# A change to a kernel

A Trainium2 kernel in raw Bass. Each change is traced through the code before it is run; then its result is given, and at the end why.

## The inputs

From the reference program:

~~~python
kernel_name = 'mk_gps_d1_gnn_r32_99d6c5'
~~~

The reference program's inputs, by name, type and shape:

~~~text
x: float32 [3125, 256]
src: int32 [53125]
dst: int32 [53125]
L0_gnn_W: float32 [256, 256]
L0_gnn_a_src: float32 [8, 32]
L0_gnn_a_dst: float32 [8, 32]
L0_mix_Wqkv: float32 [768, 256]
L0_mix_bqkv: float32 [768]
L0_mix_Wproj: float32 [256, 256]
L0_mix_bproj: float32 [256]
L0_mix_temperature: float32 [1, 8, 1, 1]
L0_ffn_W1: float32 [256, 1024]
L0_ffn_b1: float32 [1024]
L0_ffn_Wg: float32 [1024, 8]
L0_ffn_bg: float32 [8]
L0_ffn_Wd: float32 [8, 1024, 256]
L0_ffn_bd: float32 [8, 256]
~~~

## The kernel

This version passes the check below. Parts that the changes do not touch are left out, as marked.

~~~python
import concourse.bass as bass
from concourse import mybir
from contextlib import ExitStack
F32, BF16, I32 = mybir.dt.float32, mybir.dt.bfloat16, mybir.dt.int32
ALU, ACT, AX = mybir.AluOpType, mybir.ActivationFunctionType, mybir.AxisListType
ds = bass.ds
N, C, H, D = 3125, 256, 8, 32
P, T = 125, 25
E = 2 * 25000 + N
EP = 128
ET = -(-E // EP)
SLOTS = 8
SETS = ET // SLOTS
XW = C + H
ROW = 3 * XW
NACC = N + EP
HID, NE = 1024, 8
# ... lines 18 to 20 left out
FD = 17
KW = FD * D
KROW = KW + D + 2
LN_EPS = 1e-5
SCALE = float(D) ** 0.25
PRE = 8
class Stage:
    def __init__(self, sem, pre=PRE):
        self.sem, self.pre = sem, pre
    def done(self, n):
        return n + (1 + self.pre)
    def ago(self, n, depth):
        return n + (1 + self.pre - depth)
def build(nc, x, src, dst, dst0, W, a_src, WqkvT, bqkv, WprojT, bproj, temp, W1, b1, Wg, bg, Wd, bd, out,
          table, hidden, order):
    with ExitStack() as ctx:
        def sb(name, shape, dt=F32):
            return ctx.enter_context(nc.sbuf_tensor(name, shape, dt))
        def bank(name):
            return ctx.enter_context(nc.psum_tensor(name, [128, 512], F32))
        def region(*alternatives):
            found, most = [], 0
            for tensors in alternatives:
                with ExitStack() as st:
                    size = 0
                    for name, shape, dt in tensors:
                        found.append(st.enter_context(nc.sbuf_tensor(name, shape, dt)))
                        n = 2 if dt == BF16 else 4
                        for s in shape[1:]:
                            n *= s
                        size += -(-n // 32) * 32
                most = max(most, size)
            sb(f"region_{found[0].name}", [128, most // 4])
            return found
        def over(a, parts, off, dims):
            return bass.AP(a.tensor, a.offset + off, [[a.ap[0][0], parts], *dims])
        def at(a, t, lo=0, hi=None):
            hi = a.shape[-1] if hi is None else hi
            return a[:, ds(t, 1), lo:hi].rearrange("p o c -> p (o c)")
        ident = sb("ident", [128, 128])
# ... lines 61 to 63 left out
        bqkv_bc = sb("bqkv_bc", [P, 3 * C])
        bproj_bc = sb("bproj_bc", [P, C])
# ... lines 66 to 72 stand in the diff
        dloc_tile = sb("dloc_tile", [128, ET])
        span = sb("span", [128, 1])
# ... lines 75 to 85 stand in the diff
        normeps = sb("normeps", [P, 2 * H])
        Mpair = sb("Mpair", [128, 2, 4, 128])
        Mdiag = sb("Mdiag", [128, 2, 128])
        Mlin = sb("Mlin", [128, 2, 128])
        Mgram = sb("Mgram", [128, 2, 128])
        ksum = sb("ksum", [128, 2])
        vsum = sb("vsum", [128, 2])
# ... lines 93 to 103 left out
        pay = sb("pay", [P, T, 2], I32)
        slot_i = sb("slot_i", [P, T], I32)
        order_sb = sb("order_sb", [128, ST, 2], I32)
        experts_i = sb("experts_i", [1, ST], I32)
        raw_all, kkx0, qkv, ss, ss2, nrm, rcp, rn, mixo = region(
# ... lines 109 to 112 left out
        (tb_all, acc, wsum, hp, h0, h1, hT, dxn, dxs,
         lg_all, ex, r_a, r_b, r_c, r_d, r_e, r_f, r_g, r_h, ev32, hs0, hs1, hs2, hs3) = region(
            [("tb_all", [P, T, ROW], BF16)],
            [("acc", [128, 2, NACC], F32), ("wsum", [24, NACC], F32)],
            [("hp", [P, 2, HID], F32), ("h0", [P, HID], F32), ("h1", [P, HID], F32), ("hT", [128, 8, P], F32),
             ("dxn", [P, 2, C], F32), ("dxs", [128, 2, 2, P], F32),
             ("lg_all", [P, T, NE], F32), ("ex", [P, T, NE], F32), ("r_a", [P, T, NE], F32), ("r_b", [P, T, NE], F32),
# ... lines 120 to 148 stand in the diff
        s128i = sb("s128i", [1, ST], I32)
        rexp = sb("rexp", [1, ST])
# ... lines 151 to 154 left out
        B = [bank(f"bank{i}") for i in range(8)]
# ... lines 156 to 159 left out
        def sem(name):
            names.append(name)
            return ctx.enter_context(nc.semaphore(name))
        stages = []
        def stage(name, pre=PRE):
            s = Stage(sem(name), pre)
            stages.append(s)
# ... lines 167 to 174 stand in the diff
        hs_in = [sem(f"hs_in{b}") for b in range(4)]
        out_done = [sem(f"out_done{b}") for b in range(4)]
        dve_chain, pool_chain, kx_ready, kx_turned, r_shifted, r_chosen, r_counts = (sem(s) for s in (
            "dve_chain", "pool_chain", "kx_ready", "kx_turned", "r_shifted", "r_chosen", "r_counts"))
        consts, routed = sem("consts"), sem("routed")
        waited = {k: sem(f"waited_{k}") for k in ("act", "dve", "pool", "pe")}
        (a_xn, a_tr, a_xs, a_xnT, a_mm, a_raw, a_y, a_hi, a_r1, a_mid, a_lo) = (stage(s) for s in (
            "a_xn", "a_tr", "a_xs", "a_xnT", "a_mm", "a_raw", "a_y", "a_hi", "a_r1", "a_mid", "a_lo"))
# ... lines 183 to 194 stand in the diff
        (e_ix, e_tr, e_e0, e_e1, e_mm, e_t1, e_o, e_scd) = (stage(s) for s in (
            "e_ix", "e_tr", "e_e0", "e_e1", "e_mm", "e_t1", "e_o", "e_scd"))
        stats_v, stats_s, big_v, big_s, big_p = (sem(s) for s in ("stats_v", "stats_s", "big_v", "big_s", "big_p"))
        def pairs(e, body):
            with e.Fori(0, T // 2) as i:
                body(i * 2, 0, i)
                body(i * 2 + 1, 1, i)
            body(T - 1, 0, T // 2)
        def skewed(e, front, back):
            front(0, 0, 0)
            with e.Fori(0, T // 2) as i:
                front(i * 2 + 1, 1, i)
                back(i * 2, 0, i)
                front(i * 2 + 2, 0, i + 1)
                back(i * 2 + 1, 1, i)
            back(T - 1, 0, T // 2)
        def pipeline(e, count, unroll, *bodies):
            lead = max(l for _, l in bodies)
            def step(n, j, i):
                for body, l in bodies:
                    body(n + l, (j + l) % unroll, i + (j + l) // unroll)
            def edge(n):
                for body, l in bodies:
                    if 0 <= n + l < count:
                        body(n + l, (n + l) % unroll, (n + l) // unroll)
            for n in range(-lead, 0):
                edge(n)
            rounds = (count - lead) // unroll
            with e.Fori(0, rounds) as i:
                for j in range(unroll):
                    step(i * unroll + j, j, i)
            for n in range(rounds * unroll, count):
                edge(n)
        def beside_q(body):
            def shifted(t, b, i):
                body(t + T, (T + b) % 2, i + (T + b) // 2)
            return shifted
# ... lines 232 to 240 left out
        def _(sp):
# ... lines 242 to 265 left out
            for c in range(5):
                sp.dma_start(mixo[:, 5 * c:5 * c + 5, :],
                             hidden[5 * c * P:5 * (c + 1) * P, HID:HROW].rearrange("(t p) c -> p t c", p=P)).then_inc(xb_in, 16)
            sp.wait_ge(k_mm.sem, k_mm.done(T - 1))
            sp.dma_start(W1_sb[:, :, :], W1.rearrange("(k p) n -> p k n", p=128)).then_inc(late_in, 16)
            sp.dma_start(b1_bc[:, :], row_bc(b1, HID, P)).then_inc(late_in, 16)
# ... lines 272 to 278 stand in the diff
                sp.wait_ge(c_x1.sem, c_x1.done(t))
                sp.dma_start(hidden[ds(t * P, P), HID:HROW], at(mixo, t)).then_inc(x1_out, 16)
            pairs(sp, x1_store)
            def h_store(t, b, i):
                sp.wait_ge(d_ge.sem, d_ge.done(t * 2 + 1))
                sp.dma_start(hidden[ds(t * P, P), 0:HID], hb[b][:, :]).then_inc(h_dma, 16)
                sp.wait_ge(h_dma, t * 16 + 16)
                sp.sem_inc(d_hout.sem, 1)
# ... lines 287 to 293 stand in the diff
                sp.sem_inc(e_scd.sem, 1)
            pipeline(sp, ST, 4, (out_stored, 0))
        @block.gpsimd
        def _(pool):
            n = [0]
            def link(ins):
                n[0] += 1
                ins.then_inc(pool_chain, 1)
                pool.wait_ge(pool_chain, n[0])
            def gate():
                pool.sem_inc(waited["pool"], 1)
            link(pool.memset(ident[:, :], 0.0))
            link(pool.affine_select(out=ident[:, :], in_=ident[:, :], compare_op=ALU.not_equal, fill=1.0, base=0,
                                    pattern=[[-1, 128]], channel_multiplier=1))
# ... lines 308 to 313 left out
            link(pool.iota(pay[:, :, 0:1], pattern=[[P, T], [1, 1]], base=0, channel_multiplier=1))
# ... lines 315 to 329 stand in the diff
            link(pool.memset(empty[:, :], 0))
# ... lines 331 to 355 left out
            def gather(u, b, i):
# ... lines 357 to 361 left out
                for j in range(SLOTS):
                    pool.indirect_dma_start(out=rows[:, b, j, :], out_offset=None, in_=table,
                                            in_offset=bass.IndirectOffsetOnAxis(ap=iidx[:, b, j:j + 1], axis=0)
                                            ).then_inc(rows_in[b], 16)
            pipeline(pool, SETS, 2, (gather, 0))
            def regather(u, b, i):
# ... lines 368 to 372 left out
                for j in range(SLOTS):
                    pool.indirect_dma_start(out=rows[:, b, j, :], out_offset=None, in_=table,
                                            in_offset=bass.IndirectOffsetOnAxis(ap=iidx[:, b, j:j + 1], axis=0)
                                            ).then_inc(redo_in[b], 16)
            pool.wait_ge(big_v, 5)
            with if_spread(pool):
                pool.wait_ge(g_mm.sem, g_mm.done(SETS - 1))
# ... lines 380 to 395 stand in the diff
            pool.wait_ge(routed, 2)
            def fetch(s, b, i):
# ... lines 398 to 403 left out
                pool.indirect_dma_start(out=hsb[b][:, :], out_offset=None, in_=hidden,
                                        in_offset=bass.IndirectOffsetOnAxis(ap=ix[:, b:b + 1], axis=0),
# ... lines 406 to 414 left out
        def _(act):
            def gate():
                act.sem_inc(waited["act"], 1)
# ... lines 418 to 424 left out
            def raw(t, b, i):
                act.wait_ge(a_mm.sem, a_mm.done(t))
                gate()
                act.activation(at(raw_all, t), B[4 + b][0:P, 0:XW], ACT.Copy).then_inc(a_raw.sem, 1)
# ... lines 429 to 442 stand in the diff
                act.activation(kxs[:, b, :, :], xnT_all[:, :, ds(t * P, P)], ACT.Copy).then_inc(k_xs.sem, 1)
            def k_norm(t, b, i):
                act.wait_ge(k_qkv.sem, k_qkv.done(t))
                act.wait_ge(k_ss.sem, k_ss.ago(t, 1))
                act.activation(sq[:, :], qkv[:, b, 0:2 * C], ACT.Square).then_inc(k_sq.sem, 1)
                act.wait_ge(k_mx.sem, k_mx.done(t))
                act.wait_ge(k_rc.sem, k_rc.ago(t, 1))
                act.activation(nrm[:, :], ss2[:, :], ACT.Sqrt).then_inc(k_nrm.sem, 1)
            def k_keep(t, b, i):
                act.wait_ge(k_kn.sem, k_kn.done(t))
# ... lines 453 to 478 stand in the diff
                act.wait_ge(d_tr.sem, d_tr.done(t))
                act.wait_ge(d_mm.sem, d_mm.ago(t * 2, 3))
                act.activation(dxs[:, b, :, :], over(B[2][:, :], 128, 0, [[P, 2], [1, P]]), ACT.Copy).then_inc(d_xs.sem, 1)
# ... lines 482 to 501 left out
        def _(dve):
            n = [0]
            def link(ins):
                n[0] += 1
                ins.then_inc(dve_chain, 1)
                dve.wait_ge(dve_chain, n[0])
            def gate():
                dve.sem_inc(waited["dve"], 1)
# ... lines 510 to 551 left out
            link(dve.tensor_tensor(w1[:, :, :], w0, wp[0], ALU.subtract))
# ... lines 553 to 568 stand in the diff
            dve.memset(wsum[:, :], 0.0).then_inc(big_v, 1)
            dve.wait_ge(big_v, 4)
            def g_onehot(u, b, i):
# ... lines 572 to 575 left out
            def g_add(u, b, i):
# ... lines 577 to 605 left out
            def k_features(t, b, i):
                dve.wait_ge(k_nrm.sem, k_nrm.done(t))
                dve.reciprocal(rcp[:, :], nrm[:, :]).then_inc(k_rc.sem, 1)
                dve.wait_ge(k_rc.sem, k_rc.done(t))
                dve.tensor_tensor(rn[:, :], rcp[:, :], normfac[:, :], ALU.mult).then_inc(k_rn.sem, 1)
# ... lines 611 to 622 stand in the diff
                dve.wait_ge(k_acc.sem, k_acc.ago(t, 2))
                dve.tensor_tensor(over(kkx[b][:, :, :], P, 0, [[KROW, H], [D, FD], [1, D]]),
                                  over(kd[:, :, :], P, 0, [[48, H], [0, FD], [1, D]]),
# ... lines 626 to 672 stand in the diff
                dve.tensor_scalar(nn[:, :, :], over(B[4][:, :], 128, 2 * P, [[P, 2], [1, P]]), SCALE ** 4, None,
                                  ALU.add).then_inc(q_nn.sem, 1)
                dve.wait_ge(q_nn.sem, q_nn.done(t))
# ... lines 676 to 682 stand in the diff
                                                   rnn[:, g, :], ALU.add, ALU.mult)
                ins.then_inc(q_yev.sem, 1)
            def q_residual(t, b, i):
# ... lines 686 to 693 stand in the diff
                dve.wait_ge(r_mm.sem, r_mm.ago(m, 4))
                dve.tensor_scalar(onehot[:, 0, j, :], iota_bf[:, :], dloc_tile[:, ds(m, 1)], None, ALU.is_equal).then_inc(r_oh.sem, 1)
# ... lines 696 to 704 left out
            with if_spread(dve):
                dve.memset(acc[:, :, :], 0.0)
                dve.memset(wsum[:, :], 0.0).then_inc(big_v, 1)
                dve.wait_ge(big_v, 8)
# ... lines 709 to 734 stand in the diff
                                  ALU.mult, ALU.add).then_inc(d_xn.sem, 1)
# ... lines 736 to 804 left out
        def _(pe):
# ... lines 806 to 838 left out
            def k_front(t, b, i):
                pe.wait_ge(k_xs.sem, k_xs.done(t))
                pe.wait_ge(k_qkv.sem, k_qkv.ago(t, 1))
                for k in range(2):
                    pe.matmul(B[2][0:P, :], kxs[:, b, k, :], WqkvT_sb[:, k, 0:512], start=(k == 0), stop=(k == 1))
# ... lines 844 to 855 stand in the diff
                pe.wait_ge(k_kc.sem, k_kc.done(t))
# ... lines 857 to 866 left out
                for g in range(2):
                    kn = kc[:, b, 128 * g:128 * g + 128]
                    pe.matmul(B[6][:, 132 + 129 * g:132 + 129 * g + 128], kn, kn, start=False, stop=False, skip_group_check=True)
# ... lines 870 to 908 stand in the diff
                        pe.matmul(over(B[4][:, :], 128, 2 * P, [[1, 2 * P]]), blockones[:, :], over(TQ[:, :, :], 128, 0, [[1, 2 * P]]),
                                  start=True, stop=True).then_inc(q_nr.sem, 1)
# ... lines 911 to 924 stand in the diff
                    pe.wait_ge(redo_in[j // SLOTS], i * (16 * SLOTS) + 16 * SLOTS)
# ... lines 926 to 932 left out
                pe.matmul(psG[j % 2][0:24, 2 * EP:3 * EP], rows[:, j // SLOTS, j % SLOTS, 3 * C:ROW],
                          onehot[:, 0, j % 4, :], start=True, stop=True).then_inc(r_mm.sem, 1)
# ... lines 935 to 953 stand in the diff
                pe.wait_ge(d_xn.sem, d_xn.done(t))
# ... lines 955 to 1028 left out
    args.append(nc.dram_tensor("order", (ST * 128, 2), _mybir.dt.int32, kind="Internal").ap())
# ... lines 1030 to 1032 left out
~~~

## The check

Each version is built for the chip and then run in the instruction-level simulator with its race detector on. The run must end, and the outputs must be finite and agree with the reference within bounds. A version can fail by a data race, a semaphore race, a deadlock, NaN or inf, wrong values, a read of memory that it has not written, or a refusal by the build. The simulator fills memory that was never written with NaN and refuses most reads of bytes that still belong to an earlier tile.

## Change 1, to the kernel above

~~~diff
--- before.py
+++ after.py
@@ -66,7 +66,6 @@
         Wg_sb = sb("Wg_sb", [128, 8, NE])
         bg_bc = sb("bg_bc", [P, NE])
         temp_bc = sb("temp_bc", [P, H])
-        identx = sb("identx", [128, 4, 48])
         iota_bf = sb("iota_bf", [128, 128], BF16)
         src_sb = sb("src_sb", [128, ET], I32)
         dloc_set = sb("dloc_set", [128, ET])
@@ -75,11 +74,11 @@
         span_all = sb("span_all", [128, 1])
         span_i = sb("span_i", [128, 1], I32)
         base_row = sb("base_row", [1, ET], I32)
-        headsel = sb("headsel", [24, 2, 128])
+        partsum = sb("partsum", [24, NE])
         rtri = sb("rtri", [P, P])
         rones = sb("rones", [P, P])
-        pay_st = sb("pay_st", [P, 5, 2], I32)
-        slot_st = sb("slot_st", [P, 5], I32)
+        pay_st = sb("pay_st", [P, 2, 5, 2], I32)
+        slot_st = sb("slot_st", [P, 2, 5], I32)
         blockones = sb("blockones", [128, 128])
         headmask = sb("headmask", [128, 128])
         normfac = sb("normfac", [P, 2 * H])
@@ -120,29 +119,31 @@
              ("r_c", [P, NE, T], F32), ("r_d", [P, NE, T], F32), ("r_e", [P, T], F32), ("r_f", [P, NE], F32),
              ("r_g", [P, NE], I32), ("r_h", [P, NE], F32), ("ev32", [1, ST, NE], F32)],
             [(f"hs{b}", [128, HROW], F32) for b in range(4)])
-        (xnT_all, W1_sb, b1_bc, bd_bc) = region(
+        (xnT_all, W1_sb, b1_bc, bd_bc, TQ, nn, rnn, yT) = region(
             [("xnT_all", [128, 2, N], F32)],
-            [("W1_sb", [128, 2, HID], F32), ("b1_bc", [P, HID], F32), ("bd_bc", [128, NE * C], F32)])
+            [("W1_sb", [128, 2, HID], F32), ("b1_bc", [P, HID], F32), ("bd_bc", [128, NE * C], F32),
+             ("TQ", [128, 2, P], F32), ("nn", [128, 2, P], F32), ("rnn", [128, 2, P], F32), ("yT", [128, 2, P], F32)])
         (x_all, xn, xs, yw, y1, w1, waste, baseb, asrc_bc, wa_prod, iota_i, head_i, head_f,
-         qT_all, rows, kkx1, kd, kc, qn, sq, kxs,
-         qT_all2, rows2, F, sel, F0, TQ, nn, rnn, yT,
-         qT_all3, rows3, KV, KX, KL, KS,
-         Wd_sb, hsT, so, t1, ix, cs, crs, cg) = region(
-            [("x_all", [P, T, C], F32), ("xn", [P, 2, C], F32), ("xs", [128, 2, 2, P], F32), ("yw", [P, 2, C], F32),
-             ("y1", [P, 2, C], F32), ("w1", [P, T, H], F32), ("waste", [128, ET], I32), ("baseb", [128, ET], I32), ("asrc_bc", [128, C], F32),
-             ("wa_prod", [128, 2, C], F32), ("iota_i", [128, 128], I32), ("head_i", [24, 2, 128], I32),
-             ("head_f", [24, 2, 2, 128], F32)],
-            [("qT_all", [128, 2, N], F32), ("rows", [128, 2, SLOTS, ROW], BF16), ("kkx1", [P, H, KROW], F32),
-             ("kd", [P, H, 48], F32), ("kc", [P, 2, C], F32), ("qn", [P, C], F32),
+         q_all, rows, kkx1, kd, kc, sq, kxs,
+         q_all2, rows2, qq, F, qs, qd, qT, F0,
+         q_all3, rows3, KV, KL,
+         Wd_sb, hsT, so, t1, ix, c_acc, c_w, c_den, c_rcp, c_out) = region(
+            [("x_all", [P, T, C], F32), ("xn", [P, 2, C], F32), ("xs", [128, 2, 2, P], F32), ("yw", [P, 4, C], F32),
+             ("y1", [P, 4, C], F32), ("w1", [P, T, H], F32), ("waste", [128, ET], I32), ("baseb", [128, ET], I32), ("asrc_bc", [128, C], F32),
+             ("wa_prod", [128, 2, C], F32), ("iota_i", [128, 128], I32), ("head_i", [24, NE], I32),
+             ("head_f", [24, 2, NE], F32)],
+            [("q_all", [P, T, C], F32), ("rows", [128, 2, SLOTS, ROW], BF16), ("kkx1", [P, H, KROW], F32),
+             ("kd", [P, H, 48], F32), ("kc", [P, 2, C], F32),
              ("sq", [P, 2 * C], F32), ("kxs", [128, 2, 2, P], F32)],
-            [("qT_all2", [128, 2, N], F32), ("rows2", [128, 2, SLOTS, ROW], BF16), ("F", [128, H, 4, P], F32),
-             ("sel", [128, 4, 4, 128], F32), ("F0", [128, 2, 2, P], F32),
-             ("TQ", [128, 2, P], F32), ("nn", [128, 2, P], F32), ("rnn", [128, 2, P], F32), ("yT", [128, 2, P], F32)],
-            [("qT_all3", [128, 2, N], F32), ("rows3", [128, 2, SLOTS, ROW], BF16), ("KV", [128, FD, 64], F32),
-             ("KX", [128, 4, 128], F32), ("KL", [128, 2, 3, D], F32), ("KS", [128, 3, D], F32)],
+            [("q_all2", [P, T, C], F32), ("rows2", [128, 2, SLOTS, ROW], BF16), ("qq", [P, H, 16 * D], F32),
+             ("F", [128, 4, 4, P], F32), ("qs", [P, C], F32), ("qd", [P, H, 48], F32), ("qT", [128, 2, 2, P], F32),
+             ("F0", [128, 2, 2, P], F32)],
+            [("q_all3", [P, T, C], F32), ("rows3", [128, 2, SLOTS, ROW], BF16), ("KV", [128, 2, FD, D], F32),
+             ("KL", [128, 2, 3, D], F32)],
             [("Wd_sb", [128, 8, NE * C], F32), ("hsT", [128, 2, 2, 512], F32),
              ("so", [128, 2, C], F32), ("t1", [128, C], F32), ("ix", [128, 4], I32),
-             ("cs", [128, 2, P], F32), ("crs", [128, 2, P], F32), ("cg", [128, 2, P], F32)])
+             ("c_acc", [128, 2, 2, P], F32), ("c_w", [24, 2, P], F32), ("c_den", [P, 2, H], F32),
+             ("c_rcp", [P, 2, H], F32), ("c_out", [P, 2, C], F32)])
         iota8 = sb("iota8", [P, NE])
         iota8i = sb("iota8i", [P, NE], I32)
         s128 = sb("s128", [1, ST])
@@ -167,8 +168,9 @@
             return s
         x_in, w_in, e_in, c_in, late_in, wd_in = (sem(s) for s in
                                                  ("x_in", "w_in", "e_in", "c_in", "late_in", "wd_in"))
-        tab_out, x1_out, h_dma, empty_out, slot_out, order_in = (sem(s) for s in (
-            "tab_out", "x1_out", "h_dma", "empty_out", "slot_out", "order_in"))
+        tab_out, x1_out, h_dma, empty_out, order_in = (sem(s) for s in (
+            "tab_out", "x1_out", "h_dma", "empty_out", "order_in"))
+        slot_out = [sem("slot_out0"), sem("slot_out1")]
         rows_in = [sem("rows_in0"), sem("rows_in1")]
         redo_in = [sem("redo_in0"), sem("redo_in1")]
         xb_out, xb_in, xb_made, g_final = sem("xb_out"), sem("xb_in"), sem("xb_made"), sem("g_final")
@@ -183,12 +185,13 @@
         g_idx, g_oh, g_mm, g_acc = (stage(s) for s in ("g_idx", "g_oh", "g_mm", "g_acc"))
         r_idx, r_oh, r_acc = stage("r_idx"), stage("r_oh"), stage("r_acc")
         r_mm = stage("r_mm", 12)
-        (k_xs, k_mm, k_qkv, k_sq, k_ss, k_mx, k_nrm, k_rc, k_rn, k_kn, k_kkv, k_kc, k_acc, k_qt, k_qk) = (
+        (k_xs, k_mm, k_qkv, k_sq, k_ss, k_mx, k_nrm, k_rc, k_rn, k_kn, k_kkv, k_kc, k_acc) = (
             stage(s) for s in ("k_xs", "k_mm", "k_qkv", "k_sq", "k_ss", "k_mx", "k_nrm", "k_rc", "k_rn", "k_kn", "k_kkv",
-                               "k_kc", "k_acc", "k_qt", "k_qk"))
-        (q_s, q_f0, q_f, q_T, q_ym, q_tq, q_nr, q_nn, q_rn, q_yev, q_pm, q_mo) = (stage(s) for s in (
-            "q_s", "q_f0", "q_f", "q_T", "q_ym", "q_tq", "q_nr", "q_nn", "q_rn", "q_yev", "q_pm", "q_mo"))
-        (c_s, c_s1, c_rs, c_gt, c_tr, c_x1) = (stage(s) for s in ("c_s", "c_s1", "c_rs", "c_gt", "c_tr", "c_x1"))
+                               "k_kc", "k_acc"))
+        (q_qd, q_t, q_qq, q_s, q_qT, q_f0, q_f, q_p, q_T, q_tq, q_nr, q_nn, q_rn, q_yev, q_pm, q_mo) = (
+            stage(s) for s in ("q_qd", "q_t", "q_qq", "q_s", "q_qT", "q_f0", "q_f", "q_p", "q_T", "q_tq", "q_nr", "q_nn",
+                               "q_rn", "q_yev", "q_pm", "q_mo"))
+        (c_in1, c_mm, c_dn, c_rc, c_q, c_x1) = (stage(s) for s in ("c_in1", "c_mm", "c_dn", "c_rc", "c_q", "c_x1"))
         (d_xn, d_tr, d_xs, d_mm, d_hb, d_ge, d_hout, d_ht, d_e0, d_e1, d_lm, d_lg) = (stage(s) for s in (
             "d_xn", "d_tr", "d_xs", "d_mm", "d_hb", "d_ge", "d_hout", "d_ht", "d_e0", "d_e1", "d_lm", "d_lg"))
         p_idx = stage("p_idx")
@@ -272,7 +275,6 @@
             sp.dma_start(bd_bc[:, :], row_bc(bd, NE * C, 128)).then_inc(late_in, 16)
             sp.wait_ge(g_final, 1)
             sp.wait_ge(q_mo.sem, q_mo.done(T - 1))
-            sp.wait_ge(q_pm.sem, q_pm.done(T - 1))
             for e in range(NE):
                 sp.dma_start(Wd_sb[:, :, e * C:(e + 1) * C], Wd[e].rearrange("(k p) c -> p k c", p=128)).then_inc(wd_in, 16)
             def x1_store(t, b, i):
@@ -287,7 +289,8 @@
             pairs(sp, h_store)
             sp.wait_ge(x1_out, 16 * T)
             sp.wait_ge(tab_out, 16 * T)
-            sp.wait_ge(slot_out, 16 * T)
+            for b in range(2):
+                sp.wait_ge(slot_out[b], 80 * ((T // 5 + 1 - b) // 2))
             sp.dma_start(order_sb[:, :, :], order[0:ST * 128, :].rearrange("(s p) c -> p s c", p=128)).then_inc(order_in, 16)
             def out_stored(s, b, i):
                 sp.wait_ge(out_done[b], i * 16 + 16)
@@ -315,15 +318,13 @@
             link(pool.memset(headmask[:, :], 0.0))
             for hq in range(4):
                 link(pool.memset(headmask[D * hq:D * hq + D, D * hq:D * hq + D], 1.0))
-                link(pool.tensor_copy(identx[:, hq, 0:D], ident[:, D * hq:D * hq + D]))
-                link(pool.tensor_copy(identx[:, hq, D:48], ident[:, D * hq:D * hq + 16]))
             link(pool.tensor_copy(blockones[:, :], headmask[:, :]))
-            link(pool.iota(head_i[:, :, :], pattern=[[4, 2], [1, 4], [0, D]], base=0, channel_multiplier=-1))
-            link(pool.tensor_copy(head_f[:, 0, :, :], head_i[:, :, :]))
-            link(pool.tensor_scalar(headsel[:, :, :], head_f[:, 0, :, :], 0.0, None, ALU.is_equal))
+            link(pool.iota(head_i[:, :], pattern=[[1, NE]], base=0, channel_multiplier=-1))
+            link(pool.tensor_copy(head_f[:, 0, :], head_i[:, :]))
+            link(pool.tensor_scalar(partsum[:, :], head_f[:, 0, :], 0.0, None, ALU.is_equal))
             for s in (1, 2):
-                link(pool.tensor_scalar(head_f[:, 1, :, :], head_f[:, 0, :, :], -8.0 * s, None, ALU.is_equal))
-                link(pool.tensor_tensor(headsel[:, :, :], headsel[:, :, :], head_f[:, 1, :, :], ALU.add))
+                link(pool.tensor_scalar(head_f[:, 1, :], head_f[:, 0, :], -8.0 * s, None, ALU.is_equal))
+                link(pool.tensor_tensor(partsum[:, :], partsum[:, :], head_f[:, 1, :], ALU.add))
             link(pool.memset(rones[:, :], 1.0))
             link(pool.affine_select(out=rtri[:, :], in_=rones[:, :], compare_op=ALU.is_gt, fill=0.0, base=0,
                                     pattern=[[1, P]], channel_multiplier=-1))
@@ -380,16 +381,21 @@
                 pipeline(pool, SETS, 2, (regather, 0))
             pool.wait_ge(empty_out, 16)
             pool.wait_ge(routed, 1)
-            with pool.Fori(0, T // 5) as i:
-                pool.tensor_copy(slot_st[:, :], slot_i[:, ds(i * 5, 5)])
-                pool.tensor_copy(pay_st[:, :, :], pay[:, ds(i * 5, 5), :]).then_inc(p_idx.sem, 1)
-                pool.wait_ge(p_idx.sem, p_idx.done(i))
+            def place(n, b, i):
+                if isinstance(n, int) and n < 2:
+                    pass
+                else:
+                    pool.wait_ge(slot_out[b], i * 80)
+                gate()
+                pool.tensor_copy(slot_st[:, b, :], slot_i[:, ds(n * 5, 5)])
+                pool.tensor_copy(pay_st[:, b, :, :], pay[:, ds(n * 5, 5), :]).then_inc(p_idx.sem, 1)
+                pool.wait_ge(p_idx.sem, p_idx.done(n))
                 gate()
                 for j in range(5):
-                    pool.indirect_dma_start(out=order, out_offset=bass.IndirectOffsetOnAxis(ap=slot_st[:, j:j + 1], axis=0),
-                                            in_=pay_st[:, j, :], in_offset=None).then_inc(slot_out, 16)
-                pool.wait_ge(slot_out, i * 80 + 80)
-                gate()
+                    pool.indirect_dma_start(out=order, out_offset=bass.IndirectOffsetOnAxis(ap=slot_st[:, b, j:j + 1], axis=0),
+                                            in_=pay_st[:, b, j, :], in_offset=None).then_inc(slot_out[b], 16)
+            for n in range(T // 5):
+                place(n, n % 2, n // 2)
             pool.wait_ge(order_in, 16)
             pool.wait_ge(d_hout.sem, d_hout.done(T - 1))
             pool.wait_ge(x1_out, 16 * T)
@@ -429,14 +435,15 @@
             skewed(act, keep, raw)
             act.wait_ge(big_v, 3)
             act.activation(raw_all[:, :, C:XW], raw_all[:, :, C:XW], ACT.Exp).then_inc(big_s, 1)
-            def parts(t, b, i):
+            def part_hi(t, b, i):
                 act.wait_ge(a_y.sem, a_y.done(t))
                 gate()
                 act.activation(at(tb_all, t, 0, C), yw[:, b, :], ACT.Copy).then_inc(a_hi.sem, 1)
+            def part_mid(t, b, i):
                 act.wait_ge(a_r1.sem, a_r1.done(t))
                 gate()
                 act.activation(at(tb_all, t, C, 2 * C), y1[:, b, :], ACT.Copy).then_inc(a_mid.sem, 1)
-            pairs(act, parts)
+            pipeline(act, T, 4, (part_hi, 1), (part_mid, 0))
             def k_stage(t, b, i):
                 act.wait_ge(k_mm.sem, k_mm.ago(t, 2))
                 gate()
@@ -453,26 +460,41 @@
                 act.wait_ge(k_acc.sem, k_acc.ago(t, 2))
                 act.activation(kkx[b][:, :, KW:KW + D], kd[:, :, 0:D], ACT.Copy)
                 act.activation(over(kc[:, b, :], P, 0, [[D, H], [1, D]]), kd[:, :, 0:D], ACT.Copy).then_inc(k_kc.sem, 1)
-                act.wait_ge(k_qt.sem, k_qt.done(t))
-                gate()
-                act.activation(qT_all[:, :, ds(t * P, P)], over(B[7][:, :], 128, 0, [[P, 2], [1, P]]),
-                               ACT.Copy).then_inc(k_qk.sem, 1)
             act.wait_ge(tab_out, 16 * T)
             act.wait_ge(xb_out, 80)
             act.wait_ge(a_xnT.sem, a_xnT.done(T - 1))
             pipeline(act, T, 2, (k_stage, 3), (k_norm, 1), (k_keep, 1))
             act.wait_ge(big_v, 7)
-            def q_square(t, b, i):
-                act.wait_ge(q_ym.sem, q_ym.ago(t, 2))
-                gate()
-                act.activation(F0[:, b, :, :], qT_all[:, :, ds(t * P, P)], ACT.Square).then_inc(q_f0.sem, 1)
-            def q_pairs(t, b, i):
-                act.wait_ge(q_ym.sem, q_ym.ago(t, 1))
-                for h in range(H):
+            def q_copy(t, b, i):
+                act.wait_ge(q_t.sem, q_t.ago(t, 1))
+                act.wait_ge(q_qq.sem, q_qq.ago(t * 2, 1))
+                gate()
+                act.activation(qd[:, :, 0:D], over(at(q_all, t), P, 0, [[D, H], [1, D]]), ACT.Copy)
+                act.activation(qd[:, :, D:48], over(at(q_all, t), P, 0, [[D, H], [1, 16]]), ACT.Copy)
+                act.activation(qs[:, :], at(q_all, t), ACT.Copy).then_inc(q_qd.sem, 1)
+            def q_turned(t, b, i):
+                act.wait_ge(q_t.sem, q_t.done(t))
+                act.wait_ge(q_p.sem, q_p.ago(t * 8, 9))
+                act.wait_ge(q_tq.sem, q_tq.ago(t, 2))
+                act.activation(qT[:, b, :, :], over(B[7][:, :], 128, 0, [[P, 2], [1, P]]), ACT.Copy).then_inc(q_qT.sem, 1)
+                act.activation(F0[:, b, :, :], over(B[7][:, :], 128, 0, [[P, 2], [1, P]]), ACT.Square).then_inc(q_f0.sem, 1)
+            def q_pairs(h):
+                def evacuate(t, b, i):
                     act.wait_ge(q_s.sem, q_s.done(t * 8 + h))
-                    act.activation(F[:, h, :, :], over(B[2 + h % 2][:, :], 128, 0, [[P, 4], [1, P]]),
-                                   ACT.Square).then_inc(q_f.sem, 1)
-            pipeline(act, T, 2, (q_square, 1), (q_pairs, 0))
+                    act.wait_ge(q_p.sem, q_p.ago(t * 8 + h, 4))
+                    act.activation(F[:, h % 4, :, :], over(B[2 + h % 2][:, :], 128, 0, [[P, 4], [1, P]]),
+                                   ACT.Copy).then_inc(q_f.sem, 1)
+                return evacuate
+            pipeline(act, T, 2, *[(q_pairs(h), 0) for h in range(5)], (q_copy, 2), *[(q_pairs(h), 0) for h in range(5, 7)],
+                     (q_turned, 1), (q_pairs(7), 0))
+            act.wait_ge(g_final, 1)
+            act.wait_ge(q_mo.sem, q_mo.done(T - 1))
+            def c_stage(t, b, i):
+                act.wait_ge(c_mm.sem, c_mm.ago(t, 2))
+                gate()
+                act.activation(c_w[:, b, :], wsum[:, ds(t * P, P)], ACT.Copy)
+                act.activation(c_acc[:, b, :, :], acc[:, :, ds(t * P, P)], ACT.Copy).then_inc(c_in1.sem, 1)
+            pipeline(act, T, 2, (c_stage, 0))
             act.wait_ge(stats_v, 2)
             act.activation(rstd[:, :], var[:, :], ACT.Sqrt).then_inc(stats_s, 1)
             def d_keep(t, b, i):
@@ -553,16 +575,20 @@
             link(dve.tensor_copy(wp[1], w1[:, :, :]))
             link(dve.tensor_tensor(wp[2], w1[:, :, :], wp[1], ALU.subtract))
             def weigh(t, b, i):
-                dve.wait_ge(a_lo.sem, a_lo.ago(t, 2))
+                dve.wait_ge(a_hi.sem, a_hi.ago(t, 4))
+                dve.wait_ge(a_r1.sem, a_r1.ago(t, 4))
                 dve.tensor_tensor(over(yw[:, b, :], P, 0, [[D, H], [1, D]]),
                                   over(at(raw_all, t), P, 0, [[D, H], [1, D]]),
                                   over(at(raw_all, t), P, C, [[1, H], [0, D]]), ALU.mult).then_inc(a_y.sem, 1)
+            def rest(t, b, i):
                 dve.wait_ge(a_hi.sem, a_hi.done(t))
+                dve.wait_ge(a_lo.sem, a_lo.ago(t, 4))
                 dve.tensor_tensor(y1[:, b, :], yw[:, b, :], at(tb_all, t, 0, C), ALU.subtract).then_inc(a_r1.sem, 1)
+            def low(t, b, i):
                 dve.wait_ge(a_mid.sem, a_mid.done(t))
                 dve.tensor_tensor(at(tb_all, t, 2 * C, 3 * C), y1[:, b, :], at(tb_all, t, C, 2 * C),
                                   ALU.subtract).then_inc(a_lo.sem, 1)
-            pairs(dve, weigh)
+            pipeline(dve, T, 4, (weigh, 3), (rest, 2), (low, 0))
             dve.wait_ge(tab_out, 16 * T)
             dve.wait_ge(consts, 1)
             dve.memset(acc[:, :, :], 0.0)
@@ -611,12 +637,11 @@
                 dve.wait_ge(k_rn.sem, k_rn.done(t))
                 dve.wait_ge(k_kkv.sem, k_kkv.ago(t, 1))
                 dve.wait_ge(k_kc.sem, k_kc.ago(t, 1))
-                dve.wait_ge(k_qt.sem, k_qt.ago(t, 1))
                 k_rnb = over(rn[:, :], P, H, [[1, H], [0, D]])
                 dve.tensor_tensor(kd[:, :, 0:D], over(qkv[:, b, :], P, C, [[D, H], [1, D]]), k_rnb, ALU.mult)
                 dve.tensor_tensor(kd[:, :, D:48], over(qkv[:, b, :], P, C, [[D, H], [1, 16]]),
                                   over(rn[:, :], P, H, [[1, H], [0, 16]]), ALU.mult)
-                dve.tensor_tensor(over(qn[:, :], P, 0, [[D, H], [1, D]]),
+                dve.tensor_tensor(over(at(q_all, t), P, 0, [[D, H], [1, D]]),
                                   over(qkv[:, b, :], P, 0, [[D, H], [1, D]]), over(rn[:, :], P, 0, [[1, H], [0, D]]),
                                   ALU.mult).then_inc(k_kn.sem, 1)
                 dve.wait_ge(k_kn.sem, k_kn.done(t))
@@ -626,47 +651,42 @@
                                   over(kd[:, :, :], P, 0, [[48, H], [1, FD], [1, D]]), ALU.mult).then_inc(k_kkv.sem, 1)
             pipeline(dve, T, 2, (k_bias, 1), (g_onehot, 1), (k_sums, 1), (g_add, 0), (k_features, 1))
             dve.wait_ge(k_kc.sem, k_kc.done(T - 1))
-            dve.wait_ge(k_qt.sem, k_qt.done(T - 1))
             for g in range(2):
                 dve.wait_ge(k_acc.sem, k_acc.done(T - 1))
                 accA, accC = B[4 + g], B[6]
                 for dd, nd, f in ((0, 1, 0.5 / N), (1, 15, 1.0 / N), (16, 1, 0.5 / N)):
                     srcA = over(accA[:, :], 128, dd * D, [[D, nd], [1, D]]) if dd < 16 else over(accC[:, :], 128, 66 * g, [[D, 1], [1, D]])
-                    for half in range(2):
-                        link(dve.tensor_scalar(over(KV[:, :, :], 128, dd * 64 + 32 * half, [[64, nd], [1, D]]), srcA, f, None, ALU.mult))
-                link(dve.tensor_scalar(KL[:, g, 0, :], accC[:, 66 * g + D:66 * g + 2 * D], SCALE ** 2 / N, None, ALU.mult))
-                link(dve.tensor_scalar(vsum[:, g:g + 1], accC[:, 66 * g + 2 * D:66 * g + 2 * D + 1], SCALE ** 4 / N, None, ALU.mult))
-                for G in range(4):
-                    for r in range(4):
-                        link(dve.tensor_copy(KX[:, G, D * r:D * r + D], KV[:, 4 * (G + 1) - r, r:r + D]))
-                dve.sem_inc(kx_ready, 1)
-                link(dve.tensor_reduce(KS[:, 0, :], over(KV[:, :, :], 128, 64, [[1, D], [64, 16]]), AX.X, ALU.add))
-                link(dve.tensor_reduce(KS[:, 1, :], over(KV[:, :, :], 128, 64 + D - 1, [[1, D], [63, 16]]), AX.X, ALU.add))
-                link(dve.tensor_tensor(KS[:, 2, :], KS[:, 0, :], KS[:, 1, :], ALU.add))
-                link(dve.scalar_tensor_tensor(KS[:, 0, :], KS[:, 2, :], -0.5, KV[:, 0, 0:D], ALU.mult, ALU.add))
-                link(dve.transpose(KL[:, g, 2, :], KS[:, 0, :]))
-                for hq in range(4):
-                    link(dve.tensor_copy(Mdiag[D * hq:D * hq + D, g, D * hq:D * hq + D], KL[D * hq:D * hq + D, g, 2, :]))
-                link(dve.transpose(KL[:, g, 1, :], KL[:, g, 0, :]))
-                for hq in range(4):
-                    link(dve.tensor_copy(Mlin[D * hq:D * hq + D, g, D * hq:D * hq + D], KL[D * hq:D * hq + D, g, 1, :]))
+                    ins = dve.tensor_scalar(KV[:, g, dd:dd + nd, :], srcA, f, None, ALU.mult)
+                ins.then_inc(kx_ready, 1)
+                dve.tensor_scalar(KL[:, g, 0, :], accC[:, 66 * g + D:66 * g + 2 * D], SCALE ** 2 / N, None, ALU.mult)
+                dve.tensor_scalar(vsum[:, g:g + 1], accC[:, 66 * g + 2 * D:66 * g + 2 * D + 1], SCALE ** 4 / N, None, ALU.mult)
+                dve.tensor_scalar(ksum[:, g:g + 1], accC[:, 132 + 129 * g + 128:132 + 129 * g + 129], SCALE ** 2 / N, None, ALU.mult)
                 link(dve.scalar_tensor_tensor(Mgram[:, g, :], accC[:, 132 + 129 * g:132 + 129 * g + 128], 0.5 / N,
                                               headmask[:, :], ALU.mult, ALU.mult))
-                link(dve.tensor_scalar(ksum[:, g:g + 1], accC[:, 132 + 129 * g + 128:132 + 129 * g + 129], SCALE ** 2 / N, None, ALU.mult))
+                dve.transpose(KL[:, g, 2, :], KV[:, g, 0, :])
+                link(dve.transpose(KL[:, g, 1, :], KL[:, g, 0, :]))
+                for M, k in ((Mdiag, 2), (Mlin, 1)):
+                    dve.tensor_tensor(over(M[:, g, :], 128, 0, [[D, 4], [1, D]]), over(KL[:, g, k, :], 128, 0, [[0, 4], [1, D]]),
+                                      over(headmask[:, :], 128, 0, [[D, 4], [1, D]]), ALU.mult)
+            for g in range(2):
                 dve.wait_ge(kx_turned, g + 1)
-                link(dve.tensor_scalar(Mpair[:, g, :, :], over(B[2][:, :], 128, 0, [[128, 4], [1, 128]]), 0.5, None, ALU.mult))
-            for hq in range(4):
-                link(dve.tensor_tensor(over(sel[:, hq, :, :], 128, 0, [[128, 4], [D, 4], [1, D]]),
-                                       over(identx[:, hq, :], 128, 0, [[0, 4], [1, 4], [1, D]]),
-                                       over(identx[:, hq, :], 128, 4, [[4, 4], [0, 4], [1, D]]), ALU.add))
+                link(dve.tensor_copy(Mpair[:, g, :, :], over(B[2 + g][:, :], 128, 0, [[128, 4], [1, 128]])))
             dve.sem_inc(big_v, 1)
             def q_weigh(t, b, i):
                 dve.wait_ge(q_T.sem, q_T.done(t))
                 dve.wait_ge(q_nr.sem, q_nr.ago(t, 1))
                 for g in range(2):
                     ins = dve.scalar_tensor_tensor(TQ[:, g, :], B[4][:, g * P:(g + 1) * P], ksum[:, g:g + 1],
-                                                   qT_all[:, g, ds(t * P, P)], ALU.add, ALU.mult)
+                                                   qT[:, b, g, :], ALU.add, ALU.mult)
                 ins.then_inc(q_tq.sem, 1)
+            def q_features(hf):
+                def multiply(t, b, i):
+                    dve.wait_ge(q_qd.sem, q_qd.done(t))
+                    dve.wait_ge(q_s.sem, q_s.ago(t * 8 + 4 * hf, 5))
+                    dve.tensor_tensor(over(qq[:, :, :], P, 4 * hf * 16 * D, [[16 * D, 4], [D, 16], [1, D]]),
+                                      over(qd[:, :, :], P, 4 * hf * 48, [[48, 4], [0, 16], [1, D]]),
+                                      over(qd[:, :, :], P, 4 * hf * 48 + 1, [[48, 4], [1, 16], [1, D]]), ALU.mult).then_inc(q_qq.sem, 1)
+                return multiply
             def q_divide(t, b, i):
                 dve.wait_ge(q_nr.sem, q_nr.done(t))
                 dve.wait_ge(q_rn.sem, q_rn.ago(t, 1))
@@ -676,7 +696,7 @@
                 dve.wait_ge(q_yev.sem, q_yev.ago(t, 1))
                 dve.reciprocal(rnn[:, :, :], nn[:, :, :]).then_inc(q_rn.sem, 1)
                 dve.wait_ge(q_rn.sem, q_rn.done(t))
-                dve.wait_ge(q_ym.sem, q_ym.done(t))
+                dve.wait_ge(q_p.sem, q_p.done(t * 8 + 7))
                 dve.wait_ge(q_pm.sem, q_pm.ago(t, 1))
                 for g in range(2):
                     ins = dve.scalar_tensor_tensor(yT[:, g, :], psN[b][:, g * P:(g + 1) * P], vsum[:, g:g + 1],
@@ -686,8 +706,8 @@
                 dve.wait_ge(q_pm.sem, q_pm.done(t))
                 dve.tensor_tensor(at(mixo, t), B[7][0:P, 0:C], at(mixo, t), ALU.add).then_inc(q_mo.sem, 1)
             dve.wait_ge(xb_in, 80)
-            dve.wait_ge(k_qk.sem, k_qk.done(T - 1))
-            pipeline(dve, T, 2, (beside_q(g_onehot), 1), (q_weigh, 1), (q_residual, 0), (q_divide, 1), (beside_q(g_add), 0))
+            pipeline(dve, T, 2, (q_features(0), 2), (q_residual, 0), (beside_q(g_onehot), 1), (q_weigh, 1), (q_features(1), 2),
+                     (q_divide, 1), (beside_q(g_add), 0))
             last_sets(g_onehot)
             last_sets(g_add)
             def redo_onehot(m, j, i):
@@ -709,26 +729,27 @@
                 pipeline(dve, ET, 4, (redo_onehot, 2), (redo_add, 0))
                 dve.wait_ge(r_acc.sem, r_acc.done(ET - 1))
             dve.sem_inc(g_final, 1)
-            def c_tile(t, b, i):
-                dve.wait_ge(c_s.sem, c_s.done(t))
-                dve.wait_ge(c_rs.sem, c_rs.ago(t, 1))
-                dve.tensor_scalar(cs[:, :, :], over(B[2][:, :], 128, 0, [[P, 2], [1, P]]), 1e-16, None, ALU.add).then_inc(c_s1.sem, 1)
-                dve.wait_ge(c_s1.sem, c_s1.done(t))
-                dve.wait_ge(c_gt.sem, c_gt.ago(t, 1))
-                dve.reciprocal(crs[:, :, :], cs[:, :, :]).then_inc(c_rs.sem, 1)
-                dve.wait_ge(c_rs.sem, c_rs.done(t))
-                dve.wait_ge(c_tr.sem, c_tr.ago(t, 1))
-                dve.tensor_tensor(cg[:, :, :], acc[:, :, ds(t * P, P)], crs[:, :, :], ALU.mult).then_inc(c_gt.sem, 1)
-                dve.wait_ge(c_tr.sem, c_tr.done(t))
-                dve.tensor_tensor(at(mixo, t), B[3][0:P, 0:C], at(mixo, t), ALU.add).then_inc(c_x1.sem, 1)
+            def c_invert(t, b, i):
+                dve.wait_ge(c_mm.sem, c_mm.done(t))
+                dve.tensor_scalar(c_den[:, b, :], B[2 + b][0:P, C:C + H], 1e-16, None, ALU.add).then_inc(c_dn.sem, 1)
+                dve.wait_ge(c_dn.sem, c_dn.done(t))
+                dve.reciprocal(c_rcp[:, b, :], c_den[:, b, :]).then_inc(c_rc.sem, 1)
+            def c_quotient(t, b, i):
+                dve.wait_ge(c_rc.sem, c_rc.done(t))
+                dve.tensor_tensor(over(c_out[:, b, :], P, 0, [[D, H], [1, D]]), over(B[2 + b][:, :], P, 0, [[D, H], [1, D]]),
+                                  over(c_rcp[:, b, :], P, 0, [[1, H], [0, D]]), ALU.mult).then_inc(c_q.sem, 1)
+            def c_residual(t, b, i):
+                dve.wait_ge(c_q.sem, c_q.done(t))
+                dve.tensor_tensor(at(mixo, t), c_out[:, b, :], at(mixo, t), ALU.add).then_inc(c_x1.sem, 1)
+            def c_stats(t, b, i):
                 dve.wait_ge(c_x1.sem, c_x1.done(t))
                 gate()
                 dve.bn_stats(at(st_all, t), at(mixo, t))
             dve.wait_ge(q_mo.sem, q_mo.done(T - 1))
-            pairs(dve, c_tile)
+            pipeline(dve, T, 2, (c_invert, 1), (c_stats, 0), (c_quotient, 1), (c_residual, 1))
             layer_norm_stats(2)
             dve.wait_ge(late_in, 48)
-            dve.wait_ge(c_gt.sem, c_gt.done(T - 1))
+            dve.wait_ge(c_in1.sem, c_in1.done(T - 1))
             def d_norm(t, b, i):
                 dve.wait_ge(d_tr.sem, d_tr.ago(t, 2))
                 dve.tensor_scalar(dxn[:, b, :], at(mixo, t), rstd[:, ds(t, 1)], nmr[:, ds(t, 1)],
@@ -844,12 +865,6 @@
                 for k in range(2):
                     ins = pe.matmul(B[3][0:P, 0:C], kxs[:, b, k, :], WqkvT_sb[:, k, 512:768], start=(k == 0), stop=(k == 1))
                 ins.then_inc(k_mm.sem, 1)
-            def k_turn(t, b, i):
-                pe.wait_ge(k_kn.sem, k_kn.done(t))
-                pe.wait_ge(k_qk.sem, k_qk.ago(t, 1))
-                for g in range(2):
-                    ins = pe.transpose(B[7][:, g * P:(g + 1) * P], qn[:, 128 * g:128 * g + 128], ident[0:P, 0:P])
-                ins.then_inc(k_qt.sem, 1)
             def k_back(t, b, i):
                 v = qkv[:, b, 2 * C:3 * C]
                 pe.wait_ge(k_kkv.sem, k_kkv.done(t))
@@ -870,39 +885,45 @@
                     ins = pe.matmul(B[6][:, 132 + 129 * g + 128:132 + 129 * g + 129], kn, kkx[b][:, 0, 576:577],
                                     start=False, stop=False, skip_group_check=True)
                 ins.then_inc(k_acc.sem, 1)
-            pipeline(pe, T, 2, (k_back, 0), (k_front, 2), (g_set, 1), (k_turn, 1))
+            pipeline(pe, T, 2, (k_back, 0), (k_front, 2), (g_set, 1))
             for g in range(2):
                 pe.wait_ge(kx_ready, 1 + g)
                 for G in range(4):
-                    ins = pe.transpose(B[2][:, 128 * G:128 * G + 128], KX[:, G, :], ident[:, :])
+                    ins = pe.transpose(B[2 + g][:, 128 * G:128 * G + 128], over(KV[:, g, :, :], 128, (4 * G + 1) * D, [[1, 128]]),
+                                       ident[:, :])
                 ins.then_inc(kx_turned, 1)
             pe.wait_ge(big_v, 7)
+            def q_turn(t, b, i):
+                pe.wait_ge(q_qd.sem, q_qd.done(t))
+                pe.wait_ge(q_mo.sem, q_mo.ago(t, 2))
+                for g in range(2):
+                    ins = pe.transpose(B[7][:, g * P:(g + 1) * P], qs[:, 128 * g:128 * g + 128], ident[0:P, 0:P])
+                ins.then_inc(q_t.sem, 1)
             def q_tile(t, b, i):
                 pe.wait_ge(q_f0.sem, q_f0.done(t))
                 pe.wait_ge(q_yev.sem, q_yev.ago(t, 2))
                 pe.wait_ge(q_nn.sem, q_nn.ago(t, 1))
-                pe.sem_inc(waited["pe"], 1)
                 ps = psN[b]
+                for g in range(2):
+                    ins = pe.matmul(B[4][:, g * P:(g + 1) * P], Mgram[:, g, :], qT[:, b, g, :], start=True, stop=True)
+                ins.then_inc(q_T.sem, 1)
                 for g in range(2):
                     pe.matmul(ps[:, g * P:(g + 1) * P], Mdiag[:, g, :], F0[:, b, g, :], start=(g == 0), stop=False, skip_group_check=True)
                 for g in range(2):
-                    pe.matmul(ps[:, g * P:(g + 1) * P], Mlin[:, g, :], qT_all[:, g, ds(t * P, P)], start=False, stop=False, skip_group_check=True)
-                for g in range(2):
-                    ins = pe.matmul(B[4][:, g * P:(g + 1) * P], Mgram[:, g, :], qT_all[:, g, ds(t * P, P)], start=True, stop=True)
-                ins.then_inc(q_T.sem, 1)
+                    pe.matmul(ps[:, g * P:(g + 1) * P], Mlin[:, g, :], qT[:, b, g, :], start=False, stop=False, skip_group_check=True)
                 def products(h):
                     g, hq = h // 4, h % 4
                     pe.wait_ge(q_f.sem, q_f.done(t * 8 + h))
                     for G in range(4):
                         ins = pe.matmul(ps[D * hq:D * hq + D, g * P:(g + 1) * P], Mpair[:, g, G, D * hq:D * hq + D],
-                                        F[:, h, G, :], start=False, stop=(G == 3), skip_group_check=True)
-                    return ins
+                                        F[:, h % 4, G, :], start=False, stop=(G == 3), skip_group_check=True)
+                    ins.then_inc(q_p.sem, 1)
                 for h in range(H):
+                    if h % 4 == 0:
+                        pe.wait_ge(q_qq.sem, q_qq.done(t * 2 + h // 4))
                     pe.wait_ge(q_f.sem, q_f.ago(t * 8 + h, 2))
-                    pe.sem_inc(waited["pe"], 1)
                     for G in range(4):
-                        ins = pe.matmul(B[2 + h % 2][:, G * P:(G + 1) * P], sel[:, h % 4, G, :], qT_all[:, h // 4, ds(t * P, P)],
-                                        start=True, stop=True)
+                        ins = pe.transpose(B[2 + h % 2][:, G * P:(G + 1) * P], qq[:, h, 128 * G:128 * G + 128], ident[0:P, 0:P])
                     ins.then_inc(q_s.sem, 1)
                     if h == 3:
                         pe.wait_ge(q_tq.sem, q_tq.done(t))
@@ -911,14 +932,15 @@
                     if h >= 2:
                         products(h - 2)
                 products(H - 2)
-                products(H - 1).then_inc(q_ym.sem, 1)
+                products(H - 1)
             def q_project(t, b, i):
                 pe.wait_ge(q_yev.sem, q_yev.done(t))
+                pe.wait_ge(q_f0.sem, q_f0.done(t))
                 pe.wait_ge(q_mo.sem, q_mo.ago(t, 1))
                 for g in range(2):
                     ins = pe.matmul(B[7][0:P, 0:C], yT[:, g, :], WprojT_sb[:, g, :], start=(g == 0), stop=(g == 1))
                 ins.then_inc(q_pm.sem, 1)
-            pipeline(pe, T, 2, (beside_q(g_set), 0), (q_project, 0), (q_tile, 1))
+            pipeline(pe, T, 2, (beside_q(g_set), 0), (q_project, 0), (q_turn, 2), (q_tile, 1))
             last_sets(g_set)
             def redo_tile(m, j, i):
                 if j % SLOTS == 0:
@@ -935,19 +957,13 @@
             with if_spread(pe):
                 pipeline(pe, ET, 2 * SLOTS, (redo_tile, 0))
             pe.wait_ge(g_final, 1)
-            def c_front(t, b, i):
-                pe.wait_ge(c_s1.sem, c_s1.ago(t, 1))
-                pe.sem_inc(waited["pe"], 1)
+            def c_turn(t, b, i):
+                pe.wait_ge(c_in1.sem, c_in1.done(t))
+                pe.wait_ge(c_q.sem, c_q.ago(t, 2))
                 for g in range(2):
-                    ins = pe.matmul(B[2][:, g * P:(g + 1) * P], headsel[:, g, :], wsum[:, ds(t * P, P)], start=True, stop=True)
-                ins.then_inc(c_s.sem, 1)
-            def c_back(t, b, i):
-                pe.wait_ge(c_gt.sem, c_gt.done(t))
-                pe.wait_ge(c_x1.sem, c_x1.ago(t, 1))
-                for g in range(2):
-                    ins = pe.transpose(B[3][0:P, 128 * g:128 * g + 128], cg[:, g, :], ident[:, :])
-                ins.then_inc(c_tr.sem, 1)
-            skewed(pe, c_front, c_back)
+                    pe.transpose(B[2 + b][0:P, 128 * g:128 * g + 128], c_acc[:, b, g, :], ident[:, :])
+                pe.matmul(B[2 + b][0:P, C:C + H], c_w[:, b, :], partsum[:, :], start=True, stop=True).then_inc(c_mm.sem, 1)
+            pipeline(pe, T, 2, (c_turn, 0))
             pe.wait_ge(late_in, 48)
             pe.wait_ge(c_in, 112)
             def d_turn(t, b, i):
~~~

### Trace

Step 1. Hunks in order.
- Buffers: `identx` and `headsel` go; `partsum` [24,8] arrives; `pay_st` and `slot_st` get two slots.
- `TQ, nn, rnn, yT` move into the `xnT_all` region.
- The large region gets `q_all`, `qq`, `qs`, `qd`, `qT`, a four-slot `F`, a smaller `KV`/`KL`, four-slot `yw`/`y1`, and `c_acc`, `c_w`, `c_den`, `c_rcp`, `c_out`.
- Semaphores: `slot_out` becomes a pair; `k_qt`, `k_qk`, `q_ym` and the old c stages go; new q and c stages arrive.
- SP: the `q_pm` wait before `Wd_sb` goes, and the `slot_out` waits are split.
- Pool: constants, and `place` for the order scatter.
- ACT: `part_hi`/`part_mid`, `q_copy`, `q_turned`, `q_pairs(h)`, `c_stage`.
- DVE: `weigh/rest/low`, q written to `q_all`, new M-matrix setup, `q_features`, a four-part c pipeline.
- PE: `k_turn` removed, KV transposed into B[2+g], `q_turn` into B[7], qq transposes into B[2]/B[3], `c_turn`.

Step 2. Space. Old largest alternative: 25024 + 25344 + 16000 + 8192 + 2016 + 4·1024 = 80672 bytes. New alternative 3: 25600 + 25344 + 16384 + 8000 + 1024 + 1536 + 2016 + 2016 = 81920. New last one: 65536 + 8192 + 2048 + 1024 + 32 + 2016 + 1024 + 64 + 64 + 2048 = 82048. The growth of 1376 is offset by 768 (`identx`) and 1024 (`headsel`), against small additions. The `xnT_all` region holds 25024 against 8192 + 4096 + 8192 + 4096 = 24576. The total does not grow.

Step 3. `weigh/rest/low`, unroll 4. DVE at n runs weigh(n+3), rest(n+2), low(n); ACT runs hi(n+1), mid(n). Can this block? rest(3) at n=1 needs hi(3), at ACT step 2, which follows mid(1), which needs rest(1), already issued. Slot 0 of `yw` is rewritten by weigh(4), which waits for a_hi(0) and a_r1(0). `y1` slot 0 is rewritten by rest(4), which waits for a_lo(0), itself behind a_mid(0). Sound.

Step 4. `q_all` lies over `x_all`. DVE writes it after `k_rn`, hence after `k_nrm`, which ACT raises only past `act.wait_ge(xb_out, 80)` and `tab_out`. The order is transitive.

Step 5. M matrices. `KV` is read by `transpose(KL[:, g, 2, :], KV[:, g, 0, :])` after the linked `Mgram`; the second transpose is linked before the products read `KL`. The PE reads KV at (4G+1)·32, so G=3 spans 416 to 544, the end of one g. Is the algebra right? Pair (d, d+dd) for dd 1..15 has weight 1/N, dd=16 is counted twice at 0.5/N, and the diagonal has 0.5/N. Products instead of squared sums match this. `qq` overwrites KV only after DVE has waited for `kx_turned` 2. Values hold.

Step 6. `place`: n = 0, 2, 4 on slot 0 gives 240; n = 1, 3 gives 160. SP waits for 80·3 and 80·2. Reuse at n=2 waits for 80, the full count of the five DMAs on that slot. Consistent.

Step 7. q loop, prologue orders, all leads 2.
- ACT: n=-2 copy(0). n=-1 copy(1), then turned(0), because `(q_copy, 2)` precedes `(q_turned, 1)` in the list. n=0 pairs 0–4 of tile 0, copy(2), pairs 5–6, turned(1), pair 7.
- PE: n=-2 turn(0). n=-1 turn(1), tile(0). n=0 project(0), turn(2), tile(1).
- DVE: features of 0, then features of 1 with weigh(0) and divide(0).

Step 8. Who protects B[7] between turn(t), ACT's read of it, and the next writer? ACT reads with `act.activation(qT[:, b, :, :], over(B[7]...` and the Square into `F0`. PE overwrites in `q_turn(t+1)` and `q_project`. `q_turn` waits only for `q_qd.done(t)` and `q_mo.ago(t, 2)`.
Middle trip, n=5: tile(5) ran at PE step 4 and needed `q_f` of pair 7 of tile 5. ACT issues that pair after turned(6). So project(5) and turn(7) come after turned(6). The pair-7 wait orders the steady state.

Step 9. First trip: turn(1) at PE n=-1. `q_qd.done(1)` is 10 with eight preset, so it passes when copy(1) ends. `q_mo.ago(1, 2)` is 1 + 9 - 2 = 8, already met. No tile precedes turn(1), so no `q_f` wait stands before it; its only PE predecessor is turn(0). ACT's turned(0) is issued after copy(1), so the `q_qd` increment of copy(1) says nothing about it. `q_f0.done(0)` is first waited for in tile(0), which comes after turn(1).
Does copy(1) need turned(0) by another path? Its waits are `q_t` of tile 0 and `q_qq` index 1, which is DVE features from `qd`. Neither touches turned(0).
Hence after copy(1), ACT starts reading B[7] for tile 0 while PE transposes tile 1 into the same columns of B[7]. Nothing orders the two. They also share bank and quadrants, which the Trainium skill's PSUM page calls a collision needing a semaphore by bank × quadrant.

Step 10. Rest of the q loop. `turned` uses depth 9: index 8t-9 is the last product of tile t-2, value 8t, and 0 at t=0, so `qT`/`F0` reuse holds. `F[h % 4]` waits for the product four back. `qq` half 0 waits for q_s 8t-5, the last transpose of that half in tile t-1. These close.

Step 11. c loop. `c_acc`/`c_w` slot reuse waits for c_mm two back; B[2+b] reuse waits for c_q(t-2), which follows the `c_den` read. `Wd_sb` now waits for q_mo(T-1), raised by the residual that waited for q_pm(T-1), so the dropped wait is covered.

Step 12. Weighing. Setup, k loop, scatter and c loop show no fault. The one fault is B[7] at the q prologue: PE `q_turn(1)` against ACT `q_turned(0)`. It exists on every schedule, since no semaphore path joins them, and the two become ready at the same event. Corrupted tile 0 values could follow, but the race detector should report the unordered access first. Forecast: a data race in PSUM bank 7.

Verdict before the run: it fails with a data race (chance of passing: 5 in 100).

### Result

The version failed with a data race.

~~~text
PsumBankConflict: PSUM bank conflict (core 0): PE WRITE(bank7) and the earlier Activation READ(bank7) both use PSUM bank 7, partitions 0-31, and nothing orders them: the earlier instruction is Activation instruction #235 and engine PE is only synchronized with Activation instructions through #233.
Prior Instruction I-1211 : ACT Activation out=[dt.float32@F0_set:[[500, 128], [1, 250]]] in=[dt.float32@bank7_set:[[512, 128], [1, 250]], 0, 1, 0] func=ActivationFunctionType.Square  update:S[q_f0]++1
Current Instruction I-4008 :  PE Matmult wait:S[q_mo]>=8 out=[dt.float32@bank7_set:[[512, 128], [1, 125]]] in=[dt.float32@ident_set:[[128, 125], [1, 125]], dt.float32@qs_set:[[256, 125], [1, 128]]] start_tensor_calc=True stop_tensor_calc=True is_transpose=True tile_size=(128, 128) tile_position=(0, 0) 
~~~

## Trying a fix

Step 9 found it: Activation instruction #235 is the Square of `q_turned(0)`, I-4008 is `q_turn(1)`, whose `q_mo>=8` is preset. PE knows ACT through #233, the end of `q_copy(1)`. The repair places `q_turned` before `q_copy`, so `q_qd` carries the order.

~~~diff
--- before.py
+++ after.py
@@ -486,6 +486,6 @@
                                    ACT.Copy).then_inc(q_f.sem, 1)
                 return evacuate
-            pipeline(act, T, 2, *[(q_pairs(h), 0) for h in range(5)], (q_copy, 2), *[(q_pairs(h), 0) for h in range(5, 7)],
-                     (q_turned, 1), (q_pairs(7), 0))
+            pipeline(act, T, 2, *[(q_pairs(h), 0) for h in range(5)], (q_turned, 1), *[(q_pairs(h), 0) for h in range(5, 7)],
+                     (q_copy, 2), (q_pairs(7), 0))
             act.wait_ge(g_final, 1)
             act.wait_ge(q_mo.sem, q_mo.done(T - 1))
@@ -707,5 +707,5 @@
                 dve.tensor_tensor(at(mixo, t), B[7][0:P, 0:C], at(mixo, t), ALU.add).then_inc(q_mo.sem, 1)
             dve.wait_ge(xb_in, 80)
-            pipeline(dve, T, 2, (q_features(0), 2), (q_residual, 0), (beside_q(g_onehot), 1), (q_weigh, 1), (q_features(1), 2),
+            pipeline(dve, T, 2, (q_residual, 0), (q_features(0), 2), (beside_q(g_onehot), 1), (q_weigh, 1), (q_features(1), 2),
                      (q_divide, 1), (beside_q(g_add), 0))
             last_sets(g_onehot)
~~~

The swap also breaks a hidden cycle: `q_copy(2)`, second-half features of tile 1, transpose 7 of tile 0, pair 5. Another: `q_turn(2)` waits for `q_residual(0)`, queued behind `q_features(0)` of tile 2, which waits for transpose 3 of tile 1, behind that turn. Residual first breaks it. Counts and space stay; the prologue and steady state then advance. The remaining risk is a later fault that the race hid. Chance of passing: 79 in 100.

The patched version passed the check.

The run confirms that `q_turned` before `q_copy` removes the race, and that the patched version ends with right values; it was not run on a chip. This cures the fault. The two moves were tested together, so neither wait cycle is shown by a run of its own. Given up: `q_copy` no longer stands ahead of pairs 5 and 6, and the first half of the features no longer precedes the residual. A wait in `q_turn` for `q_f0.ago(t, 1)` would also order the two accesses of bank 7; it would leave both wait cycles.

## Why change 1 failed

Two engines on one PSUM bank and quadrant need an order, by the race detector and the Trainium skill's PSUM page. Before the change, `k_turn` waited for `k_qk.ago(t, 1)`, raised by ACT's read of bank 7; the change removed that wait with its stage and gave `q_turn` none in its place.

That page measures `PSUM_COLLISION` and wrong read data on trn2 for a TensorE write against a ScalarE read that overlap, and the transpose may also replace tile 0 before it is read. A chip is exposed to harm; this kernel on a chip is not run.

Behind the race stood two wait cycles, found by reading the code. The rule for them is that engines issue in order, so no wait may depend on work queued behind it, on its own engine or through others.

The trace in hindsight. The forecast was right. Step 9 decided it; step 7 gave the prologue orders it needs, and step 8 correctly limited this race to the prologue. Step 12 is false where it calls B[7] the one fault, and step 10 is false in closing the rest of the q loop: it checked buffer reuse but missed two deadlocks. Step 1 is false in two details on which nothing rests: `KV` and `KL` are not smaller, since they keep their 1088 and 192 words a partition, and of the old c stages `c_x1` stays.

On ACT, `q_copy(2)` waits for `q_qq.ago(4, 1)` = 12, the second half of the features of tile 1. That product waits for `q_s.ago(12, 5)` = 16, head 7 of tile 0, whose transpose waits for `q_f` of pair 5 of tile 0, still behind the copy.

On DVE, the first half of the features of tile 2 waits for `q_s.ago(16, 5)` = 20, head 3 of tile 1. PE transposes it after `q_turn(2)`, which waits for `q_mo.ago(2, 2)` = 9, the residual of tile 0, queued behind those features. The race lies at `q_turn(1)`, before either cycle.

Recounted: 80672, 81920 and 82048 bytes, the growth of 1376, the slot totals 240 and 160, and the depth-9 value 8t all hold. The failing run settled the bank 7 doubt; the patched version's pass also supports the closings for the scatter and the c loop. Step 4 takes the end of the `x_all` reads from `xb_out` and `tab_out`, whose increments are in left-out lines.

To carry over. When a software pipeline reuses one buffer, such as a PSUM bank, for several tiles, check the prologue trips by hand: the wait that orders a reader before the next writer in steady state may come from a stage that has not yet run, and a semaphore raised before the read does not cover it. Then follow each wait through the other engines' program order, because buffer reuse that is fully guarded can still close a cycle.
